# A change to a kernel

A Trainium2 kernel in raw Bass. Each change is traced through the code before it is run; then its result is given, and at the end why.

## The inputs

The reference program's inputs, by name, type and shape:

~~~text
x: float32 [64, 64, 128]
ctx_1024: float32 [64, 64, 128]
mask_BxS2_fk1: float32 [64, 64]
mask_BxS2_ik0: int32 [64, 64]
L0_xattn_Wq: float32 [128, 1024]
L0_xattn_Wk: float32 [128, 1024]
L0_xattn_Wv: float32 [128, 1024]
L0_xattn_Wo: float32 [1024, 128]
L0_ffn_rW1: float32 [128, 512]
L0_ffn_rb1: float32 [512]
L0_ffn_rW2: float32 [512, 512]
L0_ffn_rb2: float32 [512]
L0_ffn_rW3: float32 [512, 8]
L0_ffn_rb3: float32 [8]
L0_ffn_eW1: float32 [8, 128, 512]
L0_ffn_eb1: float32 [8, 512]
L0_ffn_eW2: float32 [8, 512, 128]
L0_ffn_eb2: float32 [8, 128]
L1_xattn_q_w: float32 [128, 128]
L1_xattn_q_b: float32 [128]
L1_xattn_k_w: float32 [128, 128]
L1_xattn_k_b: float32 [128]
L1_xattn_v_w: float32 [128, 128]
L1_xattn_v_b: float32 [128]
L1_ffn_kernel: bfloat16 [128, 128]
L1_ffn_input_scale: float32 [1]
L1_ffn_kernel_scale: float32 [1]
L1_ffn_bias: bfloat16 [128]
L2_xattn_Wq: float32 [128, 128]
L2_xattn_bq: float32 [128]
L2_xattn_Wk: float32 [128, 128]
L2_xattn_bk: float32 [128]
L2_xattn_Wv: float32 [128, 128]
L2_xattn_bv: float32 [128]
L2_xattn_Wo: float32 [128, 128]
L2_xattn_bo: float32 [128]
L2_ffn_router_w: float32 [8, 128]
L2_ffn_w1: float32 [8, 512, 128]
L2_ffn_b1: float32 [8, 512]
L2_ffn_w2: float32 [8, 128, 512]
L2_ffn_b2: float32 [8, 128]
L3_xattn_q_w: float32 [128, 128]
L3_xattn_q_b: float32 [128]
L3_xattn_k_w: float32 [128, 128]
L3_xattn_k_b: float32 [128]
L3_xattn_v_w: float32 [128, 128]
L3_xattn_v_b: float32 [128]
L3_xattn_o_w: float32 [128, 128]
L3_xattn_o_b: float32 [128]
L3_ffn_router_w: float32 [8, 128]
L3_ffn_experts_bias: float32 [8]
L3_ffn_w1: float32 [8, 128, 256]
L3_ffn_w3: float32 [8, 128, 256]
L3_ffn_w2: float32 [8, 256, 128]
L3_ffn_sw1: float32 [1, 128, 256]
L3_ffn_sw3: float32 [1, 128, 256]
L3_ffn_sw2: float32 [1, 256, 128]
~~~

## The kernel

This version passes the check below. Parts that the changes do not touch are left out, as marked.

~~~python
import itertools
from contextlib import ExitStack
import numpy as np
import concourse.bass as bass
from concourse import mybir
F32 = mybir.dt.float32
F32R = mybir.dt.float32r
BF16 = mybir.dt.bfloat16
U32 = mybir.dt.uint32
I32 = mybir.dt.int32
ALU = mybir.AluOpType
ACT = mybir.ActivationFunctionType
# ... lines 13 to 22 left out
UNITS = TILES // UNIT
UTOK = UNIT * P
# ... lines 25 to 96 left out
        self.stats = self.sb("stats", [P, TILES, 6])
# ... lines 98 to 220 left out
def wide_attention(core, later):
# ... lines 222 to 227 left out
    with ExitStack() as stack:
# ... lines 229 to 252 left out
        xhat_ready, xt_made, high_taken, low_taken = sem("xhat_ready"), sem("xt_made"), sem("high_taken"), sem("low_taken")
# ... lines 254 to 274 left out
        with nc.Block() as block:
# ... lines 276 to 454 left out
            def _(act):
# ... lines 456 to 458 left out
                for s in range(TILES + LAG):
# ... lines 460 to 506 left out
                    if starts_group(s):
                        act.wait_ge(xt_made, g + 1)
# ... lines 509 to 525 left out
            def _(pe):
# ... lines 527 to 557 left out
                for s in range(TILES + LAG):
# ... lines 559 to 620 left out
                    if starts_group(s):
# ... lines 622 to 629 left out
                        ins.then_inc(xt_made, 1)
# ... lines 631 to 661 left out
def narrow_attention(core, name, over_keys, masked_keys, later=(), early=True):
# ... lines 663 to 670 left out
    with ExitStack() as stack:
# ... lines 672 to 707 left out
        xhat_ready, xt_made, xt_taken = sem("xhat_ready"), sem("xt_made"), sem("xt_taken")
# ... lines 709 to 726 left out
        with nc.Block() as block:
# ... lines 728 to 941 left out
            def _(act):
                arrived(core, act, name)
                act.wait_ge(norm_ready, 1)
                def normalise(s):
                    if s.past(2):
                        act.wait_ge(xt_made, s.at(1, -1))
# ... lines 948 to 957 left out
                def body(s):
# ... lines 959 to 964 left out
                    if p.inside(DUOS):
                        act.wait_ge(xt_made, p.at(1, 1))
# ... lines 967 to 1027 left out
            def _(pe):
# ... lines 1029 to 1077 left out
                def x_back(u):
# ... lines 1079 to 1085 left out
                    ins.then_inc(xt_made, 1)
# ... lines 1087 to 1221 left out
def prepare_product(core, dve, parts, done):
    nc, w = core.nc, core.w
    value, power, rounded = (part[:] for part in parts)
    made = [0]
    def link(ins):
        made[0] += 1
        ins.then_inc(done, 1)
    def settled():
        dve.wait_ge(done, made[0])
    nc.vector.tensor_copy(core.ident_bf[:], w["ident"][:])
    nc.vector.tensor_tensor(core.fp8_product[:], w["fp8_scales"][:, 0:1], w["fp8_scales"][:, 1:2], ALU.mult)
    link(nc.vector.reciprocal(core.fp8_inverses[:], w["fp8_scales"][:]))
    yield
    settled()
    link(nc.vector.tensor_scalar(value, w["fp8_kernel"][:], core.fp8_inverses[:, 1:2], None, ALU.mult))
    yield
    settled()
    link(nc.vector.tensor_scalar(power.bitcast(U32), value.bitcast(U32), 0x7F800000, None, ALU.bitwise_and))
    yield
    settled()
    link(nc.vector.tensor_scalar(power, power, 2.0 ** -6, 1.5 * 2.0 ** 20, ALU.max, ALU.mult))
    yield
    settled()
    link(nc.vector.tensor_tensor(rounded, value, power, ALU.add))
    yield
    settled()
    link(nc.vector.tensor_tensor(rounded, rounded, power, ALU.subtract))
    yield
    settled()
    link(nc.vector.tensor_scalar(power, rounded, 2.0 ** 64 / 470 * 2.0 ** 64, 0.0, ALU.mult, ALU.mult))
    yield
    settled()
    link(nc.vector.tensor_tensor(core.fp8_kernel_q[:], rounded, power, ALU.add))
    yield
    settled()
PREPARE_LINKS = 9
def fp8_product(core):
    nc, w = core.nc, core.w
    with ExitStack() as stack:
        sb = lambda n, shape, dt=F32: core.sb("fp8_" + n, shape, dt, stack)
        pair = lambda n, shape, dt=F32: [sb(f"{n}{k}", shape, dt) for k in range(2)]
        sem = lambda n: core.stage_sem("fp8_" + n)
        x_bf = pair("x_bf", [P, UNIT, P], BF16)
        value, rounded, guard = pair("value", [P, UTOK]), pair("rounded", [P, UTOK]), pair("guard", [P, UTOK])
        power = sb("power", [P, UTOK])
        x_q, x_qt = pair("x_q", [P, UTOK], BF16), pair("x_qt", [P, UTOK], BF16)
        kernel_q, ident_bf, inverses, product = core.fp8_kernel_q, core.ident_bf, core.fp8_inverses, core.fp8_product
        shift = sb("shift", [P, TILES])
        y_bf, y_biased = pair("y_bf", [P, UTOK], BF16), pair("y_biased", [P, UTOK], BF16)
        shifted = sem("shifted")
        normed, valued, rounding, guarded, quantized = (sem(n) for n in ("normed", "valued", "rounding", "guarded", "quantized"))
        xt_made, xt_taken, made_y, y_cast = sem("xt_made"), sem("xt_taken"), sem("made_y"), sem("y_cast")
        y_summed, added, stats_made = sem("y_summed"), sem("added"), sem("stats_made")
        t_bank, y_bank = core.bank[0:2], core.bank[2:4]
        t_bf = [t_bank[k][:].bitcast(BF16)[:, 0:UTOK] for k in range(2)]
        x_of = lambda u: core.x[:, u * UNIT:(u + 1) * UNIT].rearrange("p a c -> p (a c)")
        ROUND = 4
        with nc.Block() as block:
            @block.vector
            def _(dve):
                def shifts(tiles):
                    nc.vector.scalar_tensor_tensor(shift[:, tiles], core.mean[:, tiles], -1.0, core.rstd[:, tiles],
                                                   ALU.mult, ALU.mult).then_inc(shifted, 1)
                shifts(FIRST_HALF)
                to_end = norm_links(core, dve, SECOND_HALF)
                for_next = norm_links(core, dve, FIRST_HALF)
                def between(u):
                    if u < 2:
                        some_links(to_end, 2)
                    if u == UNITS - 1:
                        some_links(for_next, 2)
                def round_unit(u):
                    v, r = value[u % 2][:], rounded[u % 2][:]
                    dve.wait_ge(valued, u + 1)
                    nc.vector.tensor_scalar(power[:].bitcast(U32), v.bitcast(U32), 0x7F800000, None, ALU.bitwise_and).then_inc(rounding, 1)
                    between(u)
                    dve.wait_ge(rounding, ROUND * u + 1)
                    nc.vector.tensor_scalar(power[:], power[:], 2.0 ** -6, 1.5 * 2.0 ** 20, ALU.max, ALU.mult).then_inc(rounding, 1)
                    between(u)
                    dve.wait_ge(rounding, ROUND * u + 2)
                    if u >= 2:
                        dve.wait_ge(quantized, u - 1)
                    nc.vector.tensor_tensor(r, v, power[:], ALU.add).then_inc(rounding, 1)
                    between(u)
                    dve.wait_ge(rounding, ROUND * u + 3)
# ... lines 1307 to 1318 stand in the diff
                        ins = nc.vector.bn_stats(core.stats[:, t], core.x[:, t])
                    ins.then_inc(stats_made, 1)
                for s in range(UNITS + 3):
                    if s == UNITS - 1:
                        dve.wait_ge(stats_made, UNITS // 2)
                    if s < UNITS:
                        round_unit(s)
                    if s == 1:
                        some_links(to_end, NORM_LINKS)
                        shifts(SECOND_HALF)
                    if s == UNITS:
# ... lines 1330 to 1343 stand in the diff
                    nc.gpsimd.tensor_tensor(y_biased[u % 2][:].rearrange("p (t c) -> p t c", t=UNIT),
                                            y_bf[u % 2][:].rearrange("p (t c) -> p t c", t=UNIT),
# ... lines 1346 to 1351 stand in the diff
                def normalise_unit(u):
                    if u == UNITS // 2:
                        act.wait_ge(shifted, 2)
                    if u >= 2:
                        act.wait_ge(valued, u - 1)
                    for t in range(UNIT):
                        at = u * UNIT + t
                        ins = nc.scalar.activation(x_bf[u % 2][:, t], core.x[:, at], ACT.Identity, bias=shift[:, at:at + 1],
                                                   scale=core.rstd[:, at:at + 1])
                    ins.then_inc(normed, 1)
                    act.wait_ge(normed, u + 1)
                    if u >= 2:
                        act.wait_ge(rounding, ROUND * (u - 1))
                    nc.scalar.activation(value[u % 2][:], x_bf[u % 2][:].rearrange("p t c -> p (t c)"), ACT.Copy,
                                         scale=inverses[:, 0:1]).then_inc(valued, 1)
                def guard_unit(u):
                    act.wait_ge(rounding, ROUND * (u + 1))
                    if u >= 2:
                        act.wait_ge(quantized, u - 1)
                    nc.scalar.activation(guard[u % 2][:], rounded[u % 2][:], ACT.Copy, scale=2.0 ** 64 / 470 * 2.0 ** 64
                                         ).then_inc(guarded, 1)
                def take_turned(u):
                    act.wait_ge(xt_made, u + 1)
                    if u >= 2:
                        act.wait_ge(made_y, u - 1)
                    nc.scalar.copy(x_qt[u % 2][:], t_bf[u % 2]).then_inc(xt_taken, 1)
                def cast_unit(u):
                    act.wait_ge(made_y, u + 1)
                    if u >= 2:
                        act.wait_ge(y_summed, u - 1)
                    nc.scalar.activation(y_bf[u % 2][:], y_bank[u % 2][:], ACT.Copy, scale=product[:, 0:1]).then_inc(y_cast, 1)
                normalise_unit(0)
                normalise_unit(1)
                for s in range(UNITS + 2):
                    if s < UNITS:
                        guard_unit(s)
                    if 0 <= s - 1 < UNITS:
                        take_turned(s - 1)
                    if s + 2 < UNITS:
                        normalise_unit(s + 2)
                    if 0 <= s - 1 < UNITS:
                        cast_unit(s - 1)
            @block.tensor
            def _(pe):
                for u in range(UNITS):
                    pe.wait_ge(quantized, u + 1)
                    if u >= 2:
                        pe.wait_ge(xt_taken, u - 1)
                    for t in range(UNIT):
                        ins = nc.tensor.transpose(t_bf[u % 2][:, t * P:t * P + P], x_q[u % 2][:, t * P:t * P + P], ident_bf[:])
                    ins.then_inc(xt_made, 1)
                    pe.wait_ge(xt_taken, u + 1)
                    if u >= 2:
                        pe.wait_ge(y_cast, u - 1)
                    for t in range(UNIT):
                        ins = nc.tensor.matmul(y_bank[u % 2][:, t * P:t * P + P], x_qt[u % 2][:, t * P:t * P + P], kernel_q[:],
                                               start=True, stop=True)
                    ins.then_inc(made_y, 1)
                arrived(core, pe, "route")
                keep_warm(core, core.bank[4], 12)
def unit_stats(core, dve, added, u):
    dve.wait_ge(added, u.at(1, 1))
    dve.wait_ge(added, 1)
    for t in range(UNIT):
        core.nc.vector.bn_stats(tile_of(core.stats, u, UNIT, t), tile_of(core.x, u, UNIT, t))
BLOCKS = 2 * TILES + EXPERTS
FILLED = (2 * TOKENS + EXPERTS * (P - 1)) // P
SLOT_ROWS = BLOCKS * P
PAD_TOKEN = -SLOT_ROWS % TOKENS
GATHERS = 8
OUTS = 8
STAGED = 8
TO_HIDDEN, TO_OUTPUT = 2, 5
DEEP = 4
ACT_TILES = 5
def sparse_experts(core, name, out=None):
    nc, w = core.nc, core.w
    gated = name == "moe3"
    nf = 2 if gated else 4
    hid_cols = nf * P
    cols = w[name + "_pack"].shape[2]
    w2_at = 2 * hid_cols if gated else hid_cols
    b1_at, b2_at = 1024, 1028
    first_e = 1 if gated else 0
    rows = nc.dram_tensor(name + "_rows", (TOKENS, D), F32).ap()
    by_token = lambda ap: ap.rearrange("(p t) c -> p t c", p=P)
    choices = 2 * TILES
    with ExitStack() as stack:
        sb = lambda n, shape, dt=F32: core.sb(f"{name}_{n}", shape, dt, stack)
        sem = lambda n: core.stage_sem(f"{name}_{n}")
        shift = sb("shift", [P, TILES])
        xhat = [sb(f"xhat{n}", [P, UNIT, P]) for n in range(4)]
        logits_t = [sb(f"logits_t{n}", [P, P]) for n in range(2)]
        x_t = sb("x_t", [P, UNITS if gated else 2, UTOK])
        logits = sb("logits", [P, TILES, EXPERTS])
        match = sb("match", [P, TILES, EXPERTS])
        best = sb("best", [P, 2, TILES])
        first = sb("first", [P, TILES])
        one_hot = sb("one_hot", [P, 2, TILES, EXPERTS])
        chosen = sb("chosen", [P, TILES * EXPERTS], BF16)
        per_tile = sb("per_tile", [P, 2])
        before = sb("before", [P, 2, (TILES + 1) * EXPERTS], BF16)
        counts_u = sb("counts_u", [P, EXPERTS], U32)
        blocks_of = sb("blocks_of", [P, EXPERTS])
        sums = sb("sums", [P, EXPERTS, EXPERTS])
        ends, starts = sb("ends", [P, EXPERTS]), sb("starts", [P, EXPERTS])
        ranks = sb("ranks", [P, TILES, EXPERTS])
        placed = sb("placed", [P, 2, TILES, EXPERTS])
        pos = sb("pos", [P, choices])
        pos_u = core.slot2[:].rearrange("p k t -> p (k t)")
        split_u = sb("split_u", [P, 2, choices], U32)
        split = sb("split", [P, 2, choices])
        hot = sb("hot", [P, choices * (P // 2 + BLOCKS)])
        row_hot = hot[:, 0:choices * P // 2].bitcast(BF16).rearrange("p (g r) -> p g r", g=choices)
        block_hot = hot[:, choices * P // 2:].bitcast(BF16).rearrange("p (g k b) -> p g k b", g=choices, k=2)
        in_block = sb("in_block", [P, choices, BLOCKS], BF16)
        table = sb("table", [P, 2, BLOCKS])
        dest_f, padding = sb("dest_f", [P, BLOCKS]), sb("padding", [P, BLOCKS])
        source = sb("source", [P, BLOCKS], U32)
        passed = sb("passed", [1, BLOCKS, EXPERTS])
        expert_f = sb("expert_f", [1, BLOCKS])
        expert_of = sb("expert_of", [1, BLOCKS], I32)
        apart, lean = sb("apart", [P, TILES]), sb("lean", [P, TILES])
        weight = core.weight2
        at_hidden, at_xb = 4 * cols, 4 * cols + 2 * nf * P
# ... lines 1477 to 1486 left out
        xt_made, xt_taken = sem("xt_made"), sem("xt_taken")
# ... lines 1488 to 1508 left out
        with nc.Block() as block:
# ... lines 1510 to 1532 left out
            def _(dve):
                arrived(core, dve, name, "route")
                to_end = norm_links(core, dve, SECOND_HALF)
                for u in range(UNITS):
                    if u == UNITS // 2:
                        some_links(to_end, NORM_LINKS)
                    if u >= 4:
                        dve.wait_ge(rows_stored[u % 4], DMA_INC)
                        dve.wait_ge(xt_made, u - 3)
# ... lines 1542 to 1654 left out
            def _(act):
# ... lines 1656 to 1661 left out
                for u in range(UNITS):
                    act.wait_ge(xt_made, u + 1)
# ... lines 1664 to 1705 left out
            def _(pe):
# ... lines 1707 to 1719 left out
                for u in range(UNITS + 2):
                    if u < UNITS:
# ... lines 1722 to 1726 left out
                        ins.then_inc(xt_made, 1)
# ... lines 1728 to 1832 left out
def attention_into_experts(core, d, out):
# ... lines 1834 to 1847 left out
    with ExitStack() as stack:
# ... lines 1849 to 1872 left out
        xhat_ready, xt_made, xt_taken = sem("xhat_ready"), sem("xt_made"), sem("xt_taken")
# ... lines 1874 to 1925 left out
        with nc.Block() as block:
# ... lines 1927 to 1954 left out
            def _(pool):
# ... lines 1956 to 1976 left out
                for duo in range(3, BACK_AHEAD):
                    if duo in (4, 6):
                        pool.wait_ge(xt_made, duo // 2 - 1)
# ... lines 1980 to 2334 left out
            def _(act):
# ... lines 2336 to 2358 left out
                for s in range(STEPS_ALL):
# ... lines 2360 to 2363 left out
                    if inside(p):
                        act.wait_ge(xt_made, p + 1)
# ... lines 2366 to 2387 left out
                    if inside(s):
                        act.wait_ge(norm_ready, part_of(s) + 1)
                        if s >= 2:
                            act.wait_ge(xt_made, s - 1)
# ... lines 2392 to 2451 left out
            def _(pe):
# ... lines 2453 to 2473 left out
                def x_back(u):
# ... lines 2475 to 2481 left out
                    ins.then_inc(xt_made, 1)
# ... lines 2483 to 2693 left out
    def add(self, name, key, count, first=0):
# ... lines 2695 to 3250 left out
~~~

## The check

Each version is built for the chip and then run in the instruction-level simulator with its race detector on. The run must end, and the outputs must be finite and agree with the reference within bounds. A version can fail by a data race, a semaphore race, a deadlock, NaN or inf, wrong values, a read of memory that it has not written, or a refusal by the build. The simulator fills memory that was never written with NaN and refuses most reads of bytes that still belong to an earlier tile.

## Change 1, to the kernel above

~~~diff
--- before.py
+++ after.py
@@ -1307,12 +1307,6 @@
                     nc.vector.tensor_tensor(r, r, power[:], ALU.subtract).then_inc(rounding, 1)
                     between(u)
                     dve.wait_ge(rounding, ROUND * u + 4)
-                def quantize_unit(u):
-                    dve.wait_ge(guarded, u + 1)
-                    if u >= 2:
-                        dve.wait_ge(xt_made, u - 1)
-                    nc.vector.scalar_tensor_tensor(x_q[u % 2][:], guard[u % 2][:], 0.0, rounded[u % 2][:], ALU.mult, ALU.add
-                                                   ).then_inc(quantized, 1)
                 def stats(u):
                     dve.wait_ge(added, u + 1)
                     for t in range(u * UNIT, (u + 1) * UNIT):
@@ -1330,14 +1324,17 @@
                         some_links(for_next, 4)
                     if 0 <= s - 3 < UNITS - 1:
                         stats(s - 3)
-                    if 0 <= s - 1 < UNITS:
-                        quantize_unit(s - 1)
                     if s == UNITS:
                         some_links(for_next, NORM_LINKS)
             @block.gpsimd
             def _(pool):
                 arrived(core, pool, "fp8")
-                for u in range(UNITS):
+                def quantize_unit(u):
+                    pool.wait_ge(guarded, u + 1)
+                    if u >= 2:
+                        pool.wait_ge(xt_made, u - 1)
+                    nc.gpsimd.tensor_tensor(x_q[u % 2][:], guard[u % 2][:], rounded[u % 2][:], ALU.add).then_inc(quantized, 1)
+                def add_unit(u):
                     pool.wait_ge(y_cast, u + 1)
                     if u >= 2:
                         pool.wait_ge(added, u - 1)
@@ -1346,6 +1343,11 @@
                                             w["fp8_bias"][:].unsqueeze(1).to_broadcast([P, UNIT, P]), ALU.add).then_inc(y_summed, 1)
                     pool.wait_ge(y_summed, u + 1)
                     nc.gpsimd.tensor_tensor(x_of(u), x_of(u), y_biased[u % 2][:], ALU.add).then_inc(added, 1)
+                for s in range(UNITS + 1):
+                    if s < UNITS:
+                        quantize_unit(s)
+                    if s >= 1:
+                        add_unit(s - 1)
             @block.scalar
             def _(act):
                 act.wait_ge(shifted, 1)
~~~

### Trace

1. The diff, hunk by hunk.
 - Hunk 1 removes `quantize_unit` from the vector block. It touches `x_q`, `guard`, `rounded`, and the semaphores `guarded`, `xt_made` and `quantized`.
 - Hunk 2 removes the vector call at steps s = 1..UNITS.
 - Hunk 2 also defines `quantize_unit` on GpSimd with the same waits. Its instruction is now `tensor_tensor(x_q, guard, rounded, ALU.add)`; the old one was `scalar_tensor_tensor(..., 0.0, ..., ALU.mult, ALU.add)`. The old unit loop becomes `add_unit`.
 - Hunk 3 adds a loop of UNITS + 1 trips: quantize s, then add s-1.

2. Values of UNITS. The vector line `if s == UNITS - 1: dve.wait_ge(stats_made, UNITS // 2)` precedes `stats(s - 3)` in its trip. Before trip UNITS-1, units 0 to UNITS-5 have been given stats, so UNITS - 4 >= UNITS/2 and UNITS is at least 8. UNITS = 8 serves for the traces.

3. Legality of the moved instruction. `x_q` is bf16 `[P, UTOK]`; `guard` and `rounded` are fp32 `[P, UTOK]`. All come from `sb(...)`, hence SBUF. The Trainium skill (the GPSIMD page) bars GpSimd from PSUM only, and no operand is there. Shapes agree. The Pool block already issues `tensor_tensor` adds on SBUF data. No cross-partition read is involved, so the skill's caution about Q7 cores running ahead of one another does not reach `x_q`: each core uses its own partitions, and the next reader is the PE behind `quantized`.

4. Are Pool's reads ordered after their writers? `guard[u % 2]` is written by ACT with `.then_inc(guarded, 1)`; Pool waits `guarded >= u + 1`. `rounded[u % 2]` is finished by the vector subtract, the fourth increment of `rounding` for the unit; ACT waits `rounding >= ROUND * (u + 1)` before its guard instruction. So the chain vector, ACT, Pool covers both inputs. For u = 0: rounding 4, guarded 1, then Pool. For u = 5: rounding 24, guarded 6. Closed by `pool.wait_ge(guarded, u + 1)`.

5. Are the buffers reused safely? The vector add into `rounded[u % 2]` waits `quantized >= u - 1`, which is unit u-2 read by Pool. ACT's guard write waits the same value. At u = 2 both need quantized 1, which is unit 0. `x_q[u % 2]` is overwritten after `xt_made >= u - 1`, so transposes of unit u-2 are complete. Formerly the vector wait on `quantized` was over the vector engine's own increments; now it is a real cross-engine wait, and it stands before the overwriting instruction. Only Pool increments `quantized`, once per unit, and successive increments come from one engine's instructions, each wait being for a count. No buffer race appears.

6. Does the new Pool order form a cycle? Pool runs q0, q1, a0, q2, a1, ... q7, a6, a7.
 - First trips: q0 needs guarded 1, from rounding 4. q1 needs guarded 2, from rounding 8. The vector engine does rounds 0 and 1 with no `quantized` wait. a0 needs `y_cast` 1: ACT step 1 does guard(1), take_turned(0), normalise(3), cast(0). normalise(3) waits `rounding >= 8` and `valued >= 2`, both reachable.
 - Middle, vector round(5): waits `quantized >= 4`, that is q3, which follows a2 on Pool in the order q3, a2 or q2, a1, q3. Here q3 follows a1, and a1 needs cast(1) in ACT step 2, which needs guard(2) (rounding 12) and normalise(4) (rounding 12). Round 2 is already done. `valued >= 6` for round(5) needs normalise(5) in ACT step 3, after guard(3) (rounding 16, done) and take_turned(2) (q2, done).
 - stats(2) in vector step 5 needs added 3, i.e. a2, which follows q3; q3 needs guarded 4, from round 3. a2 needs cast(2) in ACT step 3, which needs rounding 16 through normalise(5). Satisfied.
 - Last: a7 comes at trip s = 8, where `s < UNITS` is false. cast(7) is at ACT step 8, after take_turned(7), which needs xt_made 8, from q7. No cycle.

7. The removed vector wait. Removing `guarded` and `xt_made` waits from the vector queue drops no ordering that its remaining instructions use: round's overwrite has `quantized`, and stats has `added`. Closed by `dve.wait_ge(quantized, u - 1)`.

8. Does the arithmetic still mean the same? The old instruction computes `guard * 0.0 + rounded`. ACT's guard is `rounded` times `scale=2.0 ** 64 / 470 * 2.0 ** 64`, that is 2^128 / 470, about 7.2e35. Times 0.0 it gives 0 for a finite guard and NaN for an overflowed one, so the guard is only an overflow marker. `prepare_product` shows the same idiom with `ALU.mult` by `0.0` before its add. The new instruction has no factor 0.0: it computes `guard + rounded`.

9. Does `guard_unit` change so that the factor is not needed? No hunk touches it: `nc.scalar.activation(guard[u % 2][:], rounded[u % 2][:], ACT.Copy, scale=2.0 ** 64 / 470 * 2.0 ** 64)` stands with no later multiply. So for `rounded` = 1.0, `x_q` is about 7.2e35 where 1.0 was meant. Any nonzero element is too large by that factor, on every schedule.

10. Where this leads. `x_q` with |rounded| up to 448 reaches about 6.9e38 × (448/448) only if 448 × 7.2e35 is misjudged; the product is 3.2e38, still finite in fp32 and bf16. The transposes pass it on. The matmul then sums 128 products of it with `kernel_q`, so any column whose quantized dot product exceeds about 470 in size overflows fp32 to inf. Quantized operands scaled toward an fp8 range would exceed that easily; the scale values are not printed.

11. If the dot products stay small instead, `y_bf` is still about 7.2e35 times the true product, since `scale=product[:, 0:1]` undoes only the original scales. Pool adds it into `core.x`. Then `bn_stats(core.stats[:, t], core.x[:, t])` takes a second moment; deviations near 1e35 or more square to 1e70, beyond fp32's 3.4e38, so inf results there. Either route yields inf before the next normalisation.

12. Weighing. Synchronisation, legality and progress close in steps 3 to 7. The fault of step 8 is certain on every schedule: the marker is added unzeroed. Merely finite wrong values are the lesser possibility, since both routes overflow fp32 in the matmul or in the statistics. The forecast is that inf or NaN turns up.

Verdict before the run: it produces NaN or inf (chance of passing: 2 in 100).

### Result

The version produced NaN or inf.

~~~text
NonfiniteError: stats has 2048 nonfinite elements, 100%
~~~

## Trying a fix

Steps 8 and 9 found it: Pool adds `guard` unzeroed. The message's `stats`, 2048 nonfinite elements and 100%, fits step 11's spread through `core.x`. The repair must multiply the overflowed-or-finite marker by 0.0 before Pool's add; a second ACT pass does so with an instruction form already printed.

~~~diff
--- before.py
+++ after.py
@@ -1331,5 +1331,5 @@
                 arrived(core, pool, "fp8")
                 def quantize_unit(u):
-                    pool.wait_ge(guarded, u + 1)
+                    pool.wait_ge(guarded, 2 * u + 2)
                     if u >= 2:
                         pool.wait_ge(xt_made, u - 1)
@@ -1373,4 +1373,6 @@
                     nc.scalar.activation(guard[u % 2][:], rounded[u % 2][:], ACT.Copy, scale=2.0 ** 64 / 470 * 2.0 ** 64
                                          ).then_inc(guarded, 1)
+                    act.wait_ge(guarded, 2 * u + 1)
+                    nc.scalar.activation(guard[u % 2][:], guard[u % 2][:], ACT.Copy, scale=0.0).then_inc(guarded, 1)
                 def take_turned(u):
                     act.wait_ge(xt_made, u + 1)
~~~

A finite marker becomes zero and an infinite one becomes NaN, so Pool's add again yields `rounded` or the overflow mark. `guarded` now counts two per unit, all from ACT; its own wait orders the in-place pass, and Pool waits for the even count. No semaphore or space is added, and no cycle arises. The remaining risks are the handling of a zero immediate scale and a fault that the nonfinite values hid. Chance of passing: 90 in 100.

The patched version passed the check.

The run confirms that zeroing the marker on ACT cures the fault in this check with the quantize still on Pool; no chip ran it. ACT gains one pass and one wait per unit, and Pool's quantize of a unit can only start after both passes. The message's 2048 is not a multiple of 6, so it counts not the whole `core.stats` but one column of it over `FIRST_HALF`, 128 * 16 elements, which leaves the fit with step 11's spread through `core.x` standing. `prepare_product` keeps its 0.0 factor and needs no mending.

## Why change 1 failed

The rule comes from the code: `guard` is only an overflow marker and must be multiplied by zero before it is added. Before the change, the factor 0.0 in the vector engine's `scalar_tensor_tensor(..., 0.0, ..., ALU.mult, ALU.add)` did that; no wait or buffer was involved. A chip would be harmed too: this is arithmetic the code states, independent of schedule.

The trace in hindsight. The forecast was right. Step 8 decided it, and step 9 showed that nothing else supplies the factor. The patched version passed with Pool's order of work unchanged, which bears out the absence of a cycle or buffer race there.

Step 2, "UNITS is at least 8", does not follow: the code uses `UNITS // 2`, so UNITS = 7 also meets the wait, with 7 - 4 = 3 = 7 // 2. Step 6, "q3, which follows a2 on Pool", is false: the order is q2, a1, q3, a2, so q3 precedes a2, as the start of that step lists it. Its later "a2, which follows q3" is right.

The 448 in step 10 and the size of the deviations in step 11 were guesses, since the scale values are not printed. The result settles that the outcome is nonfinite rather than merely wrong.

To carry over. When a fused multiply-add such as `scalar_tensor_tensor` is moved to another engine as a plain `tensor_tensor`, check that every scalar factor survives, there or in another instruction before the result is used, above all a zero factor on an overflow marker.
